# A change to a kernel

A Trainium2 kernel in raw Bass. Each change is traced through the code before it is run; then its result is given, and at the end why.

## The inputs

The reference program's inputs, by name, type and shape:

~~~text
x: float32 [4, 1024, 256]
ctx_1024: float32 [4, 77, 256]
mask_BxS2_bk0: bool [4, 77]
L0_attn_wq: float32 [1024, 256]
L0_attn_wk: float32 [1024, 256]
L0_attn_wv: float32 [1024, 256]
L0_attn_wo: float32 [256, 1024]
L0_xattn_Wq: float32 [256, 256]
L0_xattn_bq: float32 [256]
L0_xattn_Wkv: float32 [256, 512]
L0_xattn_bkv: float32 [512]
L0_xattn_Wo: float32 [256, 256]
L0_xattn_bo: float32 [256]
L0_ffn_w_red: float32 [256, 16]
L0_ffn_wg: float32 [8, 16]
L0_ffn_W1: float32 [8, 256, 512]
L0_ffn_b1: float32 [8, 512]
L0_ffn_W2: float32 [8, 512, 256]
L0_ffn_b2: float32 [8, 256]
L1_attn_W_qkv: float32 [256, 192]
L1_attn_b_qkv: float32 [192]
L1_attn_W_out: float32 [64, 256]
L1_attn_b_out: float32 [256]
L1_xattn_in_proj_weight: float32 [256, 768]
L1_xattn_in_proj_bias: float32 [768]
L1_xattn_out_proj_weight: float32 [256, 256]
L1_xattn_out_proj_bias: float32 [256]
L1_ffn_w_r: float32 [256, 1]
L1_ffn_b_r: float32 [1]
L1_ffn_W1: float32 [256, 1024]
L1_ffn_b1: float32 [1024]
L1_ffn_W2: float32 [1024, 256]
L1_ffn_b2: float32 [256]
~~~

## The kernel

This version passes the check below. Parts that the changes do not touch are left out, as marked.

~~~python
from contextlib import ExitStack
import concourse.bass as bass
from concourse import mybir
F32 = mybir.dt.float32
F32R = mybir.dt.float32r
BF16 = mybir.dt.bfloat16
I32 = mybir.dt.int32
ALU = mybir.AluOpType
ACT = mybir.ActivationFunctionType
AX = mybir.AxisListType
P = 128
D = 256
EPS = 1e-5
class Tally:
    def __init__(self, sems):
        self.sems = sems
# ... lines 17 to 20 left out
    def inc(self, name, n=1):
        self.count[name] = self.count.get(name, 0) + n
    def at(self, name, back=0):
        value = self.count.get(name, 0) - back
        if self.reg is not None and self.per.get(name, 0):
            assert value > 0 or self.mute, name
            return self.reg * self.per[name] + value
        return value
    def loop(self, eng, trips, body):
        start = dict(self.count)
        self.mute = True
        body(0)
        self.mute = False
        per = {k: v - start.get(k, 0) for k, v in self.count.items()}
        self.count = dict(start)
        with eng.Fori(0, trips) as reg:
            self.per, self.reg = per, reg
            body(reg)
        self.per = self.reg = None
        self.count = {k: start.get(k, 0) + trips * n for k, n in per.items()}
class Writer(Tally):
    def __init__(self, nc, eng, role, sems, weights=0):
        super().__init__(sems)
        self.nc, self.eng, self.role = nc, eng, role
        self.weights = weights
    def on(self, role):
        return self.role == role and not self.mute
    def wait(self, name, value):
        if isinstance(value, int) and value <= 0:
            return
        self.eng.wait_ge(self.sems[name], value)
# ... lines 52 to 59 left out
    def link(self, ins, name):
        if ins is not None:
            ins.then_inc(self.sems[name], 1)
        self.inc(name)
        if ins is not None:
            self.wait(name, self.at(name))
# ... lines 66 to 68 left out
        self.sems = []
# ... lines 70 to 78 left out
        self.sems.append(self.nc.alloc_semaphore(name=f"{self.tag}_{name}"))
        return self.sems[-1]
class Choice(Room):
    def __init__(self, nc, ctx, X, B, w_r, b_r, W1, b1, W2, b2):
        super().__init__(nc, ctx, "h")
        NT = X.shape[1]
        self.X, self.B, self.TB = X, B, NT // B
        self.S = S = self.TB * P
# ... lines 87 to 91 left out
        self.place = self.sb("place", [P, TB], I32)
# ... lines 93 to 106 left out
        self.before = self.sb("before", [P, TB + 1])
# ... lines 108 to 112 left out
        self.at = self.sb("at", [P, NT], I32)
# ... lines 114 to 120 left out
    def constants(self, eng):
# ... lines 122 to 124 left out
        eng.iota(self.place[:, :], [[P, self.TB]], base=0, channel_multiplier=1).then_inc(self.s["cst"], 1)
        eng.wait_ge(self.s["cst"], 4)
        eng.affine_select(out=self.trib[:, :], in_=self.trib[:, :], compare_op=ALU.is_ge, fill=0.0, base=-1,
                          pattern=[[1, P]], channel_multiplier=-1).then_inc(self.s["cst"], 1)
        eng.tensor_copy(self.li[:, :], self.place[:, :]).then_inc(self.s["cst"], 1)
# ... lines 130 to 136 left out
    def weigh(self, w, b, k):
# ... lines 138 to 140 left out
        if w.on("vector"):
# ... lines 142 to 144 left out
            w.eng.tensor_tensor(self.prod[:, :, :], self.X[:, t:t + 2, :], self.wrow[:, :].unsqueeze(1).to_broadcast([P, 2, D]),
                                ALU.mult).then_inc(self.s["pr"], 1)
            w.eng.wait_ge(self.s["pr"], n + 1)
# ... lines 148 to 192 left out
    def places(self, w, b):
        TB, k = self.TB, 5 * b
        cols = slice(b * TB, (b + 1) * TB)
        if w.on("vector"):
            w.eng.scalar_tensor_tensor(out=self.u[:, :], in0=self.li[:, :], scalar=self.before[:, TB:TB + 1],
                                       in1=self.before[:, 0:TB], op0=ALU.add, op1=ALU.subtract).then_inc(self.s["pd"], 1)
            w.eng.wait_ge(self.s["pd"], k + 1)
            w.eng.tensor_tensor(self.d0[:, :], self.before[:, 0:TB], self.u[:, :], ALU.subtract).then_inc(self.s["pd"], 1)
# ... lines 201 to 205 left out
            w.eng.tensor_copy(self.at[:, cols], self.dest[:, :]).then_inc(self.s["at"], 1)
# ... lines 207 to 227 left out
def layer0_self_attention(nc, x, wqT, wkT, wvT, woT, y):
    TOK = x.shape[0]
    HD = 64
    SEG = wqT.shape[1] // HD
    ROWS = SEG * HD
    GH = 4
    GT = GH * HD
    NG = TOK // GT
    KC = ROWS // P
    SCALE = HD ** -0.5
    RING = 4
    XB = 3
    with ExitStack() as ctx:
# ... lines 241 to 243 left out
        wvh, wvl = (m.sb(n, [P, 2, SEG * HD], F32R) for n in ("wvh", "wvl"))
        wo = m.sb("wo", [P, KC, D])
# ... lines 246 to 251 left out
        qhi, qlo, khi, klo = (m.sb(n, [P, 2, GH, 512], F32R) for n in ("qhi", "qlo", "khi", "klo"))
# ... lines 253 to 257 left out
        vd = m.sb("vd", [P, 2, KC, HD])
        pr = m.sb("pr", [P, RING, ROWS])
        total = m.sb("total", [P, 2, ROWS])
        nmax = m.sb("nmax", [P, 2, KC])
        nT = m.sb("nT", [KC, 2, P])
        rowmask = m.sb("rowmask", [KC, KC, P], mybir.dt.bfloat16)
# ... lines 264 to 267 left out
        oT = m.sb("oT", [P, 2, KC, P])
        res = m.sb("res", [P, 2, D])
        bst = m.sb("bst", [P, 2, 6])
        mv = m.sb("mv", [P, 2, 2])
# ... lines 272 to 275 left out
        idle = m.sb("idle", [1, 1])
        psS = m.ps("psS", [P, 2, 2, 512])
        psX = m.ps("psX", [P, 2, 512])
        psO = m.ps("psO", [P, 512])
        psM = m.ps("psM", [P, 512])
        names = ("cst", "cstv", "wq", "wk", "wv", "w", "x", "mi", "md", "ma", "xl", "wh", "wl", "mn", "ch", "a0", "a1", "b0", "b1", "bv", "mx", "mxr", "mt", "mb", "s", "e",
                 "ad", "pv", "nm", "rec", "ot", "var", "pl", "rstd", "y", "yo", "dv")
        sems = {n: m.sem(n) for n in names}
# ... lines 284 to 296 stand in the diff
            if w.on("sync"):
                row, slot = w.fixed(g % NG * GT), w.fixed(g % XB)
                w.waits(("var", w.at("var")), ("mi", w.at("mi")))
                w.eng.dma_start(xg[:, bass.ds(slot, 1), :, :],
                                x[bass.ds(row, GT), :].rearrange("(t p) c -> p t c", p=P)).then_inc(sems["x"], 16)
                w.eng.dma_start(xs[:, :, :], x[bass.ds(row, GT), :].rearrange("(t p) c -> p t c", p=P))\
                    .then_inc(sems["x"], 16)
            w.inc("x", 32)
# ... lines 305 to 309 left out
        def misc(w, what, G, buf, more=True, bank=None, back=(0, 0), fresh=False):
            kind = what[0]
            ps = psM if bank is None else bank
            if w.on("tensor"):
                w.wait("md", w.at("md", back[0]))
                w.wait("ma", w.at("ma", back[1]))
                if kind == "T":
# ... lines 317 to 321 left out
                elif kind in "QK":
# ... lines 323 to 329 left out
                elif kind == "V":
                    _, tt, c2 = what
                    w.wait("wl", 1)
                    w.wait("xl", w.at("xl"))
                    for n, (xp, wp) in enumerate(((xh, wvh), (xh, wvl), (xl, wvh))):
# ... lines 335 to 337 left out
                elif kind == "S":
                    w.wait("ad", w.at("ad", 3 if more else 0))
                    for q in range(2):
                        last = w.eng.matmul(ps[q * HD:(q + 1) * HD, :], ones[:, :], total[:, buf, q * 512:(q + 1) * 512],
                                            start=True, stop=True)
                elif kind == "O":
                    w.wait("w", 16)
                    w.wait("ot", w.at("ot"))
                    for c in range(KC):
                        last = w.eng.matmul(ps[:, 0:D], oT[:, buf, c, :], wo[:, c, :], start=c == 0, stop=c == KC - 1)
                last.then_inc(sems["mi"], 1)
            w.inc("mi")
            if kind == "T":
                if w.on("scalar"):
                    w.wait("mi", w.at("mi"))
                    w.wait("xl", w.at("xl"))
                    w.eng.activation(xT[:, :, :].rearrange("p a b -> p (a b)"), ps[:, :], ACT.Copy).then_inc(sems["ma"], 1)
                    w.eng.activation(xh[:, :, :].rearrange("p a b -> p (a b)"), ps[:, :], ACT.Copy).then_inc(sems["ma"], 1)
                if w.on("vector"):
                    w.wait("ma", w.at("ma", -2))
                    w.eng.tensor_tensor(xl[:, :, :].rearrange("p a b -> p (a b)"), xT[:, :, :].rearrange("p a b -> p (a b)"),
                                        xh[:, :, :].rearrange("p a b -> p (a b)").bitcast(F32), ALU.subtract).then_inc(sems["xl"], 1)
                w.inc("xl")
                w.inc("ma")
            elif kind in "QK":
# ... lines 363 to 365 left out
                def dst(t):
                    v = t[:, bass.ds(buf, 1), :, c * HD:(c + 1) * HD]
                    return v.rearrange("p b h t -> p (b h) t")
                if w.on("scalar"):
                    if what == ("Q", 0) and not fresh:
                        taken(w)
                    w.wait("mi", w.at("mi"))
                    w.eng.activation(dst(hi), src, ACT.Copy).then_inc(sems["ch"], 1)
                w.inc("ch")
                if w.on("vector"):
                    if what == ("Q", 0) and not fresh:
                        taken(w)
                    w.wait("ch", w.at("ch"))
                    w.eng.tensor_tensor(dst(lo), src, dst(hi).bitcast(F32), ALU.subtract).then_inc(sems["md"], 1)
            elif kind == "V":
                _, tt, c2 = what
                if w.on("scalar"):
                    w.wait("bv", w.at("bv"))
                    w.wait("mi", w.at("mi"))
                    w.eng.activation(vg[:, tt, c2 * 512:(c2 + 1) * 512], ps[:, :], ACT.Copy).then_inc(sems["ma"], 1)
            elif kind == "S":
                if w.on("vector"):
                    w.wait("mi", w.at("mi"))
                    w.eng.transpose(turned[:, :], ps[:, :]).then_inc(sems["md"], 1)
            elif kind == "O":
                if w.on("vector"):
                    w.wait("mi", w.at("mi"))
# ... lines 393 to 407 stand in the diff
                w.wait("var", w.at("var"))
                w.link(w.eng.tensor_tensor(rstd[:, buf, 0:1], mv[:, buf, 1:2], eps[:, :], ALU.add), "pl")
                w.link(w.eng.tensor_tensor(rstd[:, buf, 1:2], rstd[:, buf, 0:1], mhalf[:, :], ALU.pow), "pl")
                w.link(w.eng.tensor_tensor(rstd[:, buf, 2:3], mv[:, buf, 0:1], rstd[:, buf, 1:2], ALU.mult), "pl")
                w.eng.tensor_tensor(rstd[:, buf, 3:4], zero[:, :], rstd[:, buf, 2:3], ALU.subtract).then_inc(sems["rstd"], 1)
            else:
                w.inc("pl", 3)
            w.inc("rstd")
        def norm_out(w, G, buf):
            if w.on("scalar"):
                w.wait("rstd", w.at("rstd"))
                w.eng.activation(res[:, buf, :], res[:, buf, :], ACT.Identity, bias=rstd[:, buf, 3:4],
                                 scale=rstd[:, buf, 1:2]).then_inc(sems["y"], 1)
            w.inc("y")
            if w.on("sync"):
                row = w.fixed(G * GT + buf * P)
                w.waits(("y", w.at("y")))
                w.eng.dma_start(y[bass.ds(row, P), :], res[:, buf, :]).then_inc(sems["yo"], 16)
            w.inc("yo", 16)
        def build(w, gbuf, j, b):
            if w.on("sync"):
                gbuf = w.fixed(gbuf)
                w.waits(("md", w.at("md")), ("s", w.at("s")))
# ... lines 431 to 435 left out
            w.inc(f"a{b}", 8 * 16)
            w.inc(f"b{b}", 4 * 16)
        def build_v(w, j, b):
            if w.on("sync"):
                w.waits(("ma", w.at("ma")), ("pv", w.at("pv", 1)))
                tt, half = j // 2, j % 2
                for c2 in range(2):
                    w.eng.dma_start(vd[c2 * HD:(c2 + 1) * HD, b, :, :],
# ... lines 444 to 458 stand in the diff
            w.inc("mx")
            if w.on("vector"):
                w.wait("mx", w.at("mx"))
                w.eng.tensor_reduce(nmax[:, half, u:u + 1], psX[:, half, :], AX.X, ALU.max, negate=True)\
                    .then_inc(sems["mxr"], 1)
            w.inc("mxr")
        def max_rows(w, b):
            if w.on("tensor"):
                w.wait("mxr", w.at("mxr"))
                for half in range(2):
                    last = w.eng.transpose(psX[0:KC, 0, half * P:(half + 1) * P], nmax[:, half, :], ident[:, :])
                last.then_inc(sems["mt"], 1)
            w.inc("mt")
            if w.on("vector"):
# ... lines 473 to 485 stand in the diff
            if w.on("tensor"):
                if a == 0:
                    if kc == 0:
                        w.wait(f"b{b}", w.at(f"b{b}"))
                    w.wait("e", w.at("e", 1))
                elif kc == 0:
                    w.wait("mb", w.at("mb"))
                kt, qt = (kB, qB) if a else (kA, qA)
                for q in range(2):
                    last = w.eng.matmul(psS[:, half, q, :], kt[:, b, kc * P:(kc + 1) * P], qt[:, b, q * 512:(q + 1) * 512],
# ... lines 496 to 501 left out
            n = w.count.get("e", 0) % RING
            if w.on("scalar"):
                w.wait("s", w.at("s"))
                w.wait("pv", w.at("pv", {0: 3, 1: 2}.get(kc, 1 - kc % 2)))
                w.wait("ad", w.at("ad", 3 if kc in (0, 5, 6, 7) else 2))
                w.eng.activation(pr[:, n, :], psS[:, half, :, :].rearrange("p a b -> p (a b)"), ACT.Exp, scale=SCALE)\
                    .then_inc(sems["e"], 1)
            w.inc("e")
        def add_up(w, kc, buf):
            if kc == 0:
                return
            n = (w.count["e"] - 1) % RING
            if w.on("gpsimd"):
                w.wait("e", w.at("e"))
                if kc == 1:
# ... lines 517 to 519 left out
                first = pr[:, (n - 1) % RING, :] if kc == 1 else total[:, buf, :]
                w.eng.tensor_tensor(total[:, buf, :], first, pr[:, n, :], ALU.add).then_inc(sems["ad"], 1)
            w.inc("ad")
        def values(w, kc, b):
            n = w.count.get("pv", 0) % RING
            if w.on("tensor"):
                if kc == 0:
# ... lines 527 to 529 left out
                for q in range(2):
                    last = w.eng.matmul(psO[q * HD:(q + 1) * HD, :], vd[:, b, kc, :], pr[:, n, q * 512:(q + 1) * 512],
                                        start=kc == 0, stop=kc == KC - 1)
                last.then_inc(sems["pv"], 1)
            w.inc("pv")
        def take_out(w):
            if w.on("scalar"):
                w.wait("pv", w.at("pv"))
                w.wait("ot", w.at("ot"))
                w.eng.activation(oU[:, :], psO[:, :], ACT.Copy).then_inc(sems["nm"], 1)
            w.inc("nm")
        def turn_back(w):
            if w.on("vector"):
                w.wait("md", w.at("md"))
                w.wait("ot", w.at("ot"))
                w.link(w.eng.reciprocal(inv[:, :], turned[:, 0:512:32]), "dv")
                w.eng.transpose(rec[:, :], inv[:, :].unsqueeze(2).to_broadcast([P, 16, 32])).then_inc(sems["rec"], 1)
            else:
                w.inc("dv")
            w.inc("rec")
        def divide(w, j):
            if w.on("gpsimd"):
                w.wait("nm", w.at("nm"))
                w.wait("rec", w.at("rec"))
                w.eng.tensor_tensor(oT[:, j // 2, :, (j % 2) * HD:(j % 2 + 1) * HD],
# ... lines 555 to 590 stand in the diff
                        if old and kc == 5:
                            divide(w, (j - 1) % GH)
                    if p == 1:
                        piece("1")
                    if p in (1, 2):
                        values(w, 2 * p - 2, b)
                        values(w, 2 * p - 1, b)
                        if p == 1 and old:
                            misc(w, ("S",), G, (j + 1) % 2)
                        if p == 1 and more:
                            build_v(w, (j + 1) % GH, nb)
                    if p == 2:
                        under = piece("2")
                        if w.on("tensor") and (j, "2b") in SLOTS:
                            w.wait("mxr", w.at("mxr"))
                        piece("2b", bank=psX[:, 1, :], under=under)
                for kc in range(KC - 4, KC):
                    values(w, kc, b)
# ... lines 609 to 622 stand in the diff
            banks = [psS[:, i // 2, i % 2, :] for i in range(4)] + [psX[:, i, :] for i in range(2)] + [psM[:, :]]
            load_x(w, 0)
# ... lines 625 to 660 stand in the diff
        @block.sync
        def _(eng):
            w = walk(Writer(nc, eng, "sync", sems, weights=16))
            w.wait("yo", w.at("yo"))
        @block.gpsimd
        def _(eng):
            make_identity(eng, ident, sems["cst"])
            eng.memset(mhalf[:, :], -0.5).then_inc(sems["cst"], 1)
            eng.memset(eps[:, :], EPS).then_inc(sems["cst"], 1)
# ... lines 670 to 672 left out
            eng.affine_select(out=rowmask[:, :, :], in_=rowmask[:, :, :], compare_op=ALU.not_equal, fill=1.0, base=0,
                              pattern=[[-1, KC], [0, P]], channel_multiplier=1).then_inc(sems["cst"], 1)
# ... lines 675 to 677 left out
        def _(eng):
# ... lines 679 to 681 left out
            eng.wait_ge(sems["cstv"], 3)
            eng.memset(kB[0:KC, :, :].bitcast(F32), 1.0).then_inc(sems["cstv"], 1)
            eng.wait_ge(sems["cst"], 7)
            walk(Writer(nc, eng, "vector", sems))
        @block.scalar
        def _(eng):
            for t, src, n in ((wq, wqT, "wq"), (wk, wkT, "wk"), (pr[:, 0:2, :], wvT, "wv")):
                eng.dma_start(t if n == "wv" else t[:, :, :], src.rearrange("(a p) o -> p a o", p=P)).then_inc(sems[n], 16)
# ... lines 690 to 697 stand in the diff
            eng.wait_ge(sems["cst"], 2)
            eng.wait_ge(sems["cstv"], 4)
            walk(Writer(nc, eng, "tensor", sems))
def cross_attention(nc, tag, X, y, kv, w_q, b_q, w_k, b_k, w_v, b_v, w_o, b_o, mask, hall=None):
    B, TK, _ = kv.shape
    NT = X.shape[1]
    H, HD, R, NQ = 16, 16, 32, 4
    BT = 512
# ... lines 706 to 709 left out
    RB = 3
    NS = 16 * (4 if mask is not None else 3)
    K4 = NQ * TK
    with ExitStack() as ctx:
        m = Room(nc, ctx, tag)
        wq, wk = (m.sb(n, [P, 2, NQ * P]) for n in ("wq", "wk"))
        wv, wo = (m.sb(n, [P, 2, D]) for n in ("wv", "wo"))
# ... lines 717 to 735 left out
        E = m.sb("E", [TK, 2, NQ, BT])
# ... lines 737 to 741 left out
        res = m.sb("res", [P, 2, 2, D])
        bst = m.sb("bst", [P, 2, 2, 6])
        mv = m.sb("mv", [P, 2, 2, 2])
# ... lines 745 to 748 left out
        idle = m.sb("idle", [1, 1])
        psS = m.ps("psS", [P, NQ, 512])
        psO = m.ps("psO", [P, 512])
        psM = m.ps("psM", [P, RB, 512])
        names = ("cst", "cstv", "x", "cx", "wk", "wq", "wv", "wo", "mi", "m0", "m1", "m2", "k", "kf", "kb", "qr", "qm", "s",
                 "ex", "pv", "tk", "dv", "ot", "xb", "var", "pl", "rstd", "y")
        sems = {n: m.sem(n) for n in names}
        block = ctx.enter_context(nc.Block())
        came = {}
        def bank(w):
            return w.count.get("mi", 0) % RB
        def turn_context(w, cc):
            k = bank(w)
            if w.on("tensor"):
                w.wait(f"m{k}", w.at(f"m{k}"))
                w.wait("cx", 16)
                for b in range(B):
                    last = w.eng.transpose(psM[:, k, b * TK:(b + 1) * TK], cx[:, b, cc * P:(cc + 1) * P], ident[0:TK, 0:TK])
                last.then_inc(sems["mi"], 1)
            w.inc("mi")
            if w.on("scalar"):
                w.wait("mi", w.at("mi"))
                w.eng.activation(cxT[:, cc, :], psM[:, k, 0:B * TK], ACT.Copy).then_inc(sems[f"m{k}"], 1)
            w.inc(f"m{k}")
            came["cx", cc] = (f"m{k}", w.at(f"m{k}"))
        def turn_mask(w):
# ... lines 775 to 781 left out
            if w.on("vector"):
                w.wait("mi", w.at("mi"))
                w.eng.tensor_copy(mb[:, :], psM[0:TK, k, 0:B * P:P]).then_inc(sems[f"m{k}"], 1)
# ... lines 785 to 816 left out
        def context_values(w, half):
            k = bank(w)
            if w.on("tensor"):
                w.wait("wv", 32)
# ... lines 821 to 828 left out
            if w.on("vector"):
                w.wait("wv", 32)
# ... lines 831 to 874 left out
        def largest(w, n, c, tt):
            b = n // BB
            k = bank(w)
            if w.on("tensor"):
                if n == 0 and tt == 0:
                    w.wait("kb", 4 * c + 4)
                w.wait("qr", 4 * n + c + 1)
                w.wait(f"m{k}", w.at(f"m{k}"))
                w.eng.matmul(psM[:, k, 0:K4], qR[:, n % 2, c, tt * P:(tt + 1) * P],
                             kblk[:, c, b, :, :].rearrange("p i k -> p (i k)"), start=True, stop=True).then_inc(sems["mi"], 1)
            w.inc("mi")
            if w.on("vector"):
                w.wait("mi", w.at("mi"))
                w.eng.tensor_reduce(nmx[:, tt, 4 * c:4 * c + 4], psM[:, k, 0:K4].rearrange("p (i k) -> p i k", k=TK), AX.X, ALU.max,
                                    negate=True).then_inc(sems[f"m{k}"], 1)
            w.inc(f"m{k}")
            came["max", tt] = (f"m{k}", w.at(f"m{k}"))
        def turn_max(w, n):
# ... lines 893 to 900 left out
            if w.on("scalar"):
                w.wait("mi", w.at("mi"))
                w.wait("qm", w.at("qm"))
                w.eng.activation(nT[:, :], psM[0:H, k, :], ACT.Copy).then_inc(sems[f"m{k}"], 1)
# ... lines 905 to 962 left out
        def add_bias(w, n, half):
            if w.on("gpsimd"):
                if n == 0 and half == 0:
                    w.wait("wo", 32)
                w.wait("var", w.at("var", 1))
# ... lines 968 to 971 left out
        def outputs(w, n, half):
# ... lines 973 to 985 left out
            if w.on("vector"):
# ... lines 987 to 996 left out
                w.eng.bn_aggr(mv[:, half, 1, :], bst[:, half, 1, :]).then_inc(sems["var"], 1)
# ... lines 998 to 1001 left out
            if w.on("gpsimd"):
                if n or half:
                    w.wait("y", w.at("y"))
                w.wait("var", w.at("var"))
# ... lines 1006 to 1008 left out
                w.eng.tensor_tensor(rstd[:, half, 3, :], zero[:, :], rstd[:, half, 2, :], ALU.subtract).then_inc(sems["rstd"], 1)
# ... lines 1010 to 1019 left out
        def rank(w, b):
            k = bank(w)
            if w.on("tensor"):
                w.wait(f"m{k}", w.at(f"m{k}"))
                hall.rank(w, b, psM[:, k, :]).then_inc(sems["mi"], 1)
            w.inc("mi")
            if w.on("vector"):
                w.wait("mi", w.at("mi"))
                w.eng.tensor_copy(hall.before[:, :], psM[:, k, 0:hall.TB + 1]).then_inc(sems[f"m{k}"], 1)
# ... lines 1029 to 1152 left out
        def _(eng):
# ... lines 1154 to 1157 left out
            eng.dma_start(wv[:, :, :], w_v.rearrange("(a p) o -> p a o", p=P)).then_inc(sems["wv"], 16)
            eng.dma_start(bv[:, :], b_v.partition_broadcast(P)).then_inc(sems["wv"], 16)
# ... lines 1160 to 1214 left out
def sort_by_expert(nc, X, xT, w_red, wg, score, pos, rows, xs):
    NT = X.shape[1]
    E, G = wg.shape
# ... lines 1218 to 1220 left out
    with ExitStack() as ctx:
# ... lines 1222 to 1236 left out
        first = m.sb("first", [P, E])
# ... lines 1238 to 1247 left out
        at = m.sb("at", [P, NT, E])
# ... lines 1249 to 1260 left out
        sems = {n: m.sem(n) for n in names}
# ... lines 1262 to 1272 left out
        def turn(w, k):
# ... lines 1274 to 1283 left out
            if w.on("scalar") and on_scalar(k):
                w.wait("tr", k + 1)
                w.eng.activation(dst, src, ACT.Copy).then_inc(sems["xa"], 1)
# ... lines 1287 to 1289 left out
        def shrink(w, s):
# ... lines 1291 to 1300 left out
            if w.on("scalar"):
                w.wait("r", s + 1)
                w.eng.activation(xr[:, s, :], psR[:, s, :], ACT.Copy).then_inc(sems["re"], 1)
# ... lines 1304 to 1317 left out
        def _(eng):
            eng.wait_ge(sems["wz"], 1)
            eng.dma_start(wr[:, :, 0:G], w_red.rearrange("(a p) g -> p a g", p=P)).then_inc(sems["w"], 16)
# ... lines 1321 to 1327 left out
        def _(eng):
            make_identity(eng, ident, sems["cst"])
            eng.memset(half[:, :], 0.5).then_inc(sems["cst"], 1)
            for e in range(E):
                eng.memset(first[:, e:e + 1], float(E - e)).then_inc(sems["cst"], 1)
# ... lines 1333 to 1350 left out
        def _(eng):
            eng.preload_act_table(ACT.Exp)
            w = Writer(nc, eng, "scalar", sems)
            for k in range(PAIRS):
                turn(w, k)
                if k == PAIRS // 2:
                    w.wait("nt", 1)
                    eng.activation(wnT[:, :], psW[:, 0:E], ACT.Copy).then_inc(sems["nte"], 1)
# ... lines 1359 to 1381 left out
        def _(eng):
# ... lines 1383 to 1398 left out
            w.link(eng.tensor_copy(nums[:, :], ints[:, :]), "dv")
            w.wait("l", 8)
            logit = psT[:, :, 0:NT // 4 * E].rearrange("p q (t e) -> p q t e", e=E)
            w.link(eng.tensor_reduce(mx[:, :].rearrange("p (q t) -> p q t", q=4), logit, AX.X, ALU.max), "dv")
            eng.tensor_tensor(lg[:, :, :].rearrange("p (q t) e -> p q t e", q=4), logit,
                              spread(mx).rearrange("p (q t) e -> p q t e", q=4), ALU.subtract).then_inc(sems["lgd"], 1)
            w.wait("lgd", 1)
            w.link(eng.tensor_scalar(hit0[:, :, :], lg[:, :, :], 0.0, None, ALU.is_equal), "dv")
            w.link(eng.tensor_tensor(hit1[:, :, :], hit0[:, :, :], first[:, :].unsqueeze(1).to_broadcast([P, NT, E]), ALU.mult), "dv")
            w.link(eng.tensor_reduce(hm[:, :], hit1[:, :, :], AX.X, ALU.max), "dv")
            eng.tensor_tensor(hit[:, :, :], hit1[:, :, :], spread(hm), ALU.is_equal).then_inc(sems["hit"], 1)
            w.wait("ex", 1)
            w.link(eng.tensor_reduce(sm[:, :], ex[:, :, :], AX.X, ALU.add), "dv")
            w.link(eng.reciprocal(score[:, :], sm[:, :]), "dv")
            w.wait("mm", 1)
            w.link(eng.tensor_copy(tot[:, :, :].rearrange("p t e -> p (t e)"), psR[:, 0, 0:NT * E]), "dv")
            w.link(eng.tensor_copy(scan[:, 0, 0:1, :], tot[:, 0:1, :]), "dv")
            w.link(eng.tensor_tensor(scan[:, 0, 1:, :], tot[:, 1:, :], tot[:, 0:NT - 1, :], ALU.add), "dv")
            k, reach = 0, 2
            while reach < NT:
                eng.tensor_copy(scan[:, 1 - k, 0:reach, :], scan[:, k, 0:reach, :]).then_inc(sems["dv"], 1)
                w.inc("dv")
                w.link(eng.tensor_tensor(scan[:, 1 - k, reach:, :], scan[:, k, reach:, :], scan[:, k, 0:NT - reach, :], ALU.add), "dv")
# ... lines 1422 to 1424 left out
            w.link(eng.tensor_reduce(tiles[:, :], over[:, :, :], AX.X, ALU.add), "dv")
            w.link(eng.tensor_copy(ends[:, 0:1], tiles[:, 0:1]), "dv")
            for e in range(1, E):
                w.link(eng.tensor_tensor(ends[:, e:e + 1], ends[:, e - 1:e], tiles[:, e:e + 1], ALU.add), "dv")
            w.link(eng.tensor_tensor(base[:, :], ends[:, :], tiles[:, :], ALU.subtract), "dv")
            w.link(eng.tensor_scalar(base[:, :], base[:, :], float(P), None, ALU.mult), "dv")
            w.link(eng.tensor_tensor(at[:, :, :], scan[:, k, :, :], tot[:, :, :], ALU.subtract), "dv")
# ... lines 1432 to 1434 left out
            w.link(eng.tensor_tensor(at[:, :, :], at[:, :, :], base[:, :].unsqueeze(1).to_broadcast([P, NT, E]), ALU.add), "dv")
            w.link(eng.tensor_tensor(at[:, :, :], at[:, :, :], hit[:, :, :], ALU.mult), "dv")
            w.link(eng.tensor_reduce(posf[:, :], at[:, :, :], AX.X, ALU.add), "dv")
# ... lines 1438 to 1440 left out
            w.link(eng.tensor_reduce(rowf[:, :, 1], past[:, :, :], AX.X, ALU.add), "dv")
            w.link(eng.tensor_scalar(rowf[:, :, 1], rowf[:, :, 1], float(E - 1), None, ALU.min), "dv")
            w.link(eng.tensor_scalar(rowf[:, :, 0], rowf[:, :, 1], float(P), nums[:, NJ + NT:], ALU.mult, ALU.add), "dv")
            w.link(eng.tensor_copy(rows[:, :, :], rowf[:, :, :]), "dv")
            w.wait("pos", 1)
def chosen_mlp(nc, X, hall, back, out):
    B, TB, S, KEEP = hall.B, hall.TB, hall.S, hall.KEEP
# ... lines 1448 to 1450 left out
    GR = 4
    with ExitStack() as ctx:
# ... lines 1453 to 1460 left out
        res = m.sb("res", [P, 2, GR, D])
        bst = m.sb("bst", [P, 2, GR, 6])
        mv = m.sb("mv", [P, 2, GR, 2])
        rs = m.sb("rs", [P, 2, 2, GR])
        nb = m.sb("nb", [P, 2, GR])
        mhalf = m.sb("mhalf", [P, 1])
        eps = m.sb("eps", [P, 1])
        idle = m.sb("idle", [1, 1])
# ... lines 1469 to 1474 left out
        sems = {n: m.sem(n) for n in names}
        block = ctx.enter_context(nc.Block())
        def rank(w, b):
# ... lines 1478 to 1480 left out
            if w.on("vector"):
                w.wait("rk", b - 1)
                w.eng.tensor_copy(hall.before[:, :], psP[:, 0:TB + 1]).then_inc(sems["cp"], 1)
# ... lines 1484 to 1489 left out
        def turn(w, b):
# ... lines 1491 to 1497 left out
            for cc in range(2):
                if w.on("scalar"):
                    w.wait("tr", b + 1)
                    w.eng.activation(xT[:, cc, b * KEEP:(b + 1) * KEEP], psT[:, cc, :], ACT.Copy).then_inc(sems["xt"], 1)
# ... lines 1502 to 1516 left out
        def down(w, b, i):
# ... lines 1518 to 1532 left out
            if w.on("sync"):
                w.wait("od", n + 1)
                w.eng.dma_start(back[b][i * P:(i + 1) * P, :], ob[:, b % 2, i, :]).then_inc(sems[f"st{b}"], 16)
# ... lines 1536 to 1543 left out
        def pick(w, b, t):
            n = b * TB + t
            if w.on("scalar"):
                w.eng.wait_ge(hall.s["sel"], 2 * b + 2)
                w.wait(f"g{t}", 16 * (b + 1))
                w.eng.activation(og[:, t, :], og[:, t, :], ACT.Copy, scale=hall.sel[:, n:n + 1]).then_inc(sems["pk"], 1)
        def add(w, b, k, pair):
            q = (2 * b + k) % 2
            first = b * TB + k * GR
            if w.on("vector"):
# ... lines 1554 to 1560 left out
                for i in (2 * pair, 2 * pair + 1):
                    w.wait("sum", first + i + 1)
                    w.eng.bn_stats(bst[:, q, i, :], res[:, q, i, :]).then_inc(sems["bn"], 1)
                if pair:
                    w.wait("var", first)
                    w.wait("bn", first + GR)
                    w.eng.memset(idle[:, :], 0.0)
                    for i in range(GR):
                        w.eng.bn_aggr(mv[:, q, i, :], bst[:, q, i, :]).then_inc(sems["var"], 1)
        def root(w, b, k):
            q = (2 * b + k) % 2
            if w.on("gpsimd"):
                w.wait("var", (2 * b + k + 1) * GR)
                w.wait("y", (2 * b + k - 1) * GR)
                w.link(w.eng.tensor_tensor(rs[:, q, 0, :], mv[:, q, :, 1], eps[:, :].to_broadcast([P, GR]), ALU.add), "pl")
                w.eng.tensor_tensor(rs[:, q, 1, :], rs[:, q, 0, :], mhalf[:, :].to_broadcast([P, GR]), ALU.pow)\
                    .then_inc(sems["rstd"], 1)
        def shift(w, b, k):
            q = (2 * b + k) % 2
            if w.on("vector"):
                w.wait("rstd", 2 * b + k + 1)
                w.eng.scalar_tensor_tensor(out=nb[:, q, :], in0=mv[:, q, :, 0], scalar=-1.0, in1=rs[:, q, 1, :],
                                           op0=ALU.mult, op1=ALU.mult).then_inc(sems["nb"], 1)
        def normed(w, b, k):
            q = (2 * b + k) % 2
            row = (b * TB + k * GR) * P
            if w.on("scalar"):
                w.wait("nb", 2 * b + k + 1)
# ... lines 1589 to 1714 left out
def layer1_self_attention(nc, X, xT, w_qkv, b_qkv, w_out, b_out, B):
    NT = X.shape[1]
    TB = NT // B
    S = TB * P
    HD = w_out.shape[0]
    KC = S // P
    SCALE = HD ** -0.5
    NW = 16 * 7
    with ExitStack() as ctx:
# ... lines 1724 to 1735 left out
        pr = m.sb("pr", [P, 2, S])
# ... lines 1737 to 1745 left out
        res = m.sb("res", [P, 2, 2, D])
        bst = m.sb("bst", [P, 2, 2, 6])
        mv = m.sb("mv", [P, 2, 2, 2])
# ... lines 1749 to 1752 left out
        idle = m.sb("idle", [1, 1])
        psS = m.ps("psS", [P, 2, 2, 512])
# ... lines 1755 to 1758 left out
        sems = {n: m.sem(n) for n in names}
        block = ctx.enter_context(nc.Block())
        came = {}
        def bank(w):
# ... lines 1763 to 1833 left out
        def largest(w, b, u):
            k, d = bank(w), b % 2
            if w.on("tensor"):
                if u == 0:
                    w.wait(*came["q", b])
                    w.wait(*came["k", b, 0])
                    w.wait(*came["k", b, 1])
                w.wait(f"m{k}", w.at(f"m{k}"))
                w.eng.matmul(psX[:, k, :], qA[:, d, (u // 2) * P:(u // 2 + 1) * P], kA[:, d, (u % 2) * 512:(u % 2 + 1) * 512],
                             start=True, stop=True).then_inc(sems["mi"], 1)
            w.inc("mi")
            if w.on("vector"):
                w.wait("mi", w.at("mi"))
                w.eng.tensor_reduce(mxs[:, u // 2, u % 2:u % 2 + 1], psX[:, k, :], AX.X, ALU.max).then_inc(sems[f"m{k}"], 1)
            w.inc(f"m{k}")
# ... lines 1849 to 1853 left out
                w.link(w.eng.tensor_reduce(mall[:, :], mxs[:, :, :], AX.X, ALU.max), "dv")
                w.link(w.eng.tensor_scalar(m16[:, 0:KC], mall[:, :], -1.0, None, ALU.mult), "dv")
# ... lines 1856 to 1905 left out
        def divide(w, b):
            if w.on("scalar"):
                w.wait("pv", w.at("pv"))
                w.wait("ot", w.at("ot"))
                w.eng.activation(oU[:, :], psO[:, :, :].rearrange("p a b -> p (a b)"), ACT.Copy).then_inc(sems["nm"], 1)
# ... lines 1911 to 1920 left out
        def add_bias(w, b, i):
            if w.on("gpsimd"):
                w.wait("var", w.at("var", 1))
# ... lines 1924 to 1927 left out
        def outputs(w, b, i):
# ... lines 1929 to 1937 left out
            if w.on("vector"):
# ... lines 1939 to 1948 left out
                w.eng.bn_aggr(mv[:, h, 1, :], bst[:, h, 1, :]).then_inc(sems["var"], 1)
# ... lines 1950 to 1953 left out
            if w.on("gpsimd"):
                w.wait("y", 2 * (b * TB // 2 + i - 1))
                w.wait("var", w.at("var"))
# ... lines 1957 to 1959 left out
                w.eng.tensor_tensor(rstd[:, h, 3, :], zero[:, :], rstd[:, h, 2, :], ALU.subtract).then_inc(sems["rstd"], 1)
# ... lines 1961 to 2066 left out
        def _(eng):
# ... lines 2068 to 2070 left out
            for off in (0, KC):
                eng.affine_select(out=rowmask[:, :, :], in_=rowmask[:, :, :], compare_op=ALU.not_equal, fill=1.0,
                                  base=-off, pattern=[[-1, KC], [0, P]], channel_multiplier=1).then_inc(sems["cst"], 1)
# ... lines 2074 to 2101 left out
def expert_mlps(nc, xs, rows, W1, b1, W2, b2, os):
    E, _, H = W1.shape
    NJ = rows.shape[1]
    HC = H // P
    SLOTS = 4
# ... lines 2107 to 2109 left out
    with ExitStack() as ctx:
# ... lines 2111 to 2116 left out
        at = m.sb("at", [P, SLOTS, 2], I32)
# ... lines 2118 to 2121 left out
        idle = m.sb("idle", [1, 1])
# ... lines 2123 to 2126 left out
        sems = {n: m.sem(n) for n in ("cst", "w", "x0", "x1", "w0", "w1", "w2", "w3", "cp", "id", "tr", "xt", "h", "he", "o", "od", "st0", "st1")}
# ... lines 2128 to 2134 left out
        def fetch(w, j, slot):
            if w.on("gpsimd"):
# ... lines 2137 to 2141 left out
                w.eng.tensor_tensor(idle[:, :], one[:, :], one[:, :], ALU.add).then_inc(sems["id"], 1)
# ... lines 2143 to 2164 left out
        def up(w, slot, ahead=0):
            par = slot % 2
            if w.on("tensor"):
                w.wait(f"w{slot}", w.at(f"w{slot}"))
                w.wait("xt", w.at("xt", ahead))
# ... lines 2170 to 2203 left out
        def tile(w, j, slot, left=SLOTS):
# ... lines 2205 to 2251 left out
def add_experts(nc, X, xT, score, pos, os, hall):
    NT = X.shape[1]
    GR = 4
    NG = NT // GR
    with ExitStack() as ctx:
# ... lines 2257 to 2259 left out
        res = m.sb("res", [P, 2, GR, D])
        bst = m.sb("bst", [P, 2, GR, 6])
        mv = m.sb("mv", [P, 2, GR, 2])
        rs = m.sb("rs", [P, 2, 2, GR])
        nb = m.sb("nb", [P, 2, GR])
        mhalf = m.sb("mhalf", [P, 1])
        eps = m.sb("eps", [P, 1])
        idle = m.sb("idle", [1, 1])
        psT = m.ps("psT", [P, 4, 512])
        names = ["cst", "sum", "bn", "var", "pl", "rstd", "nb", "y", "tr", "xa", "xv"] + [f"g{t}" for t in range(NT)]
        sems = {n: m.sem(n) for n in names}
# ... lines 2271 to 2275 left out
        def add(w, j):
            q = j % 2
            if w.on("vector"):
                w.wait("y", (j - 1) * GR)
                for i in range(GR):
# ... lines 2281 to 2284 left out
                    if i:
                        w.wait("sum", t)
                        w.eng.bn_stats(bst[:, q, i - 1, :], res[:, q, i - 1, :]).then_inc(sems["bn"], 1)
                w.wait("sum", (j + 1) * GR)
                w.eng.bn_stats(bst[:, q, GR - 1, :], res[:, q, GR - 1, :]).then_inc(sems["bn"], 1)
                w.wait("var", j * GR)
                w.wait("bn", (j + 1) * GR)
                w.eng.memset(idle[:, :], 0.0)
                for i in range(GR):
                    w.eng.bn_aggr(mv[:, q, i, :], bst[:, q, i, :]).then_inc(sems["var"], 1)
        def root(w, j):
            q = j % 2
            if w.on("gpsimd"):
                w.wait("var", (j + 1) * GR)
                w.wait("y", (j - 1) * GR)
                w.link(w.eng.tensor_tensor(rs[:, q, 0, :], mv[:, q, :, 1], eps[:, :].to_broadcast([P, GR]), ALU.add), "pl")
                w.eng.tensor_tensor(rs[:, q, 1, :], rs[:, q, 0, :], mhalf[:, :].to_broadcast([P, GR]), ALU.pow)\
                    .then_inc(sems["rstd"], 1)
        def shift(w, j):
            q = j % 2
            if w.on("vector"):
                w.wait("rstd", j + 1)
                w.eng.scalar_tensor_tensor(out=nb[:, q, :], in0=mv[:, q, :, 0], scalar=-1.0, in1=rs[:, q, 1, :],
                                           op0=ALU.mult, op1=ALU.mult).then_inc(sems["nb"], 1)
        def normed(w, j):
            q = j % 2
            if w.on("scalar"):
                w.wait("nb", j + 1)
# ... lines 2313 to 2315 left out
        def turn(w, j):
            for h in range(2):
                bank = 2 * (j % 2) + h
# ... lines 2319 to 2329 left out
                if h == 0 and w.on("scalar"):
                    w.wait("tr", n + 1)
                    w.eng.activation(dst, src, ACT.Copy).then_inc(sems["xa"], 1)
# ... lines 2333 to 2381 left out
def two_layers(nc, a, out):
    B, TK, _ = a["ctx"].shape
    TOK = a["x"].shape[0]
    NT = TOK // P
    E = a["L0_ffn_W1"].shape[0]
# ... lines 2387 to 2422 left out
    for n, (wq, bq, wk, bk, wv, bv, wo, bo) in cross.items():
# ... lines 2424 to 2445 left out
~~~

## The check

Each version is built for the chip and then run in the instruction-level simulator with its race detector on. The run must end, and the outputs must be finite and agree with the reference within bounds. A version can fail by a data race, a semaphore race, a deadlock, NaN or inf, wrong values, a read of memory that it has not written, or a refusal by the build. The simulator fills memory that was never written with NaN and refuses most reads of bytes that still belong to an earlier tile. The race detector takes semaphore waits and drains, with what follows from them, as order. Queue order serves between TensorE's matmuls and transposes, except in the row-tile case below; on another engine it does not order a compute instruction's write after an earlier compute instruction's read, whatever the distance. It also counts as data races, when nothing orders them, two engines on one PSUM bank and 32-partition quadrant, reads included; two matmuls from different row tiles of one tiling mode into one bank and quadrant; and two Pool instructions in which different Q7 cores both read or both write the same 16 partitions, the cores being counted from each operand's start partition. A wait on an engine's compute instruction covers its earlier compute instructions. Most reads of SBUF or PSUM bytes last written under another tensor's name are refused, padding included.

## Change 1, to the kernel above

~~~diff
--- before.py
+++ after.py
@@ -284,13 +284,13 @@
         block = ctx.enter_context(nc.Block())
         def task_list():
             slots = dict(zip(PLACES, QK, strict=True))
-            slots[0, "3"] = slots[2, "3b"] = ("O",)
+            slots[0, "3d"] = slots[2, "3b"] = ("O",)
             slots[2, "3"] = ("T",)
             for n, place in enumerate(((0, "k6"), (1, "k1"), (2, "k6"), (2, "k7"))):
                 slots[place] = ("V", n // 2, n % 2)
             return slots
         QK = [("Q", c) for c in range(KC)] + [("K", c) for c in range(KC)]
-        PLACES = [(3, "1"), (3, "3"), (3, "3b"), (3, "3c"), (3, "3d"), (0, "1"), (0, "3b"), (0, "3c"),
+        PLACES = [(3, "1"), (3, "3"), (3, "3b"), (3, "3c"), (3, "3d"), (0, "1"), (0, "3"), (0, "3b"),
                   (1, "1"), (1, "3"), (1, "3b"), (1, "3c"), (1, "3d"), (2, "1"), (2, "2"), (2, "2b")]
         SLOTS = task_list()
         def load_x(w, g):
@@ -393,15 +393,16 @@
                     w.wait("yo", w.at("yo"))
                     xr = xg[:, bass.ds(G % XB, 1), buf, :].rearrange("p a c -> p (a c)")
                     w.eng.tensor_tensor(res[:, buf, :], ps[:, 0:D], xr, ALU.add).then_inc(sems["md"], 1)
-                    w.wait("md", w.at("md", -1))
-                if w.on("vector"):
-                    w.link(w.eng.bn_stats(bst[:, buf, :], res[:, buf, :]), "dv")
-                    w.eng.memset(idle[:, :], 0.0)
-                    w.eng.bn_aggr(mv[:, buf, :], bst[:, buf, :]).then_inc(sems["var"], 1)
-                else:
-                    w.inc("dv")
-                w.inc("var")
             w.inc("ma" if kind in "TV" else "md")
+        def moments(w, buf):
+            if w.on("vector"):
+                w.wait("md", w.at("md"))
+                w.link(w.eng.bn_stats(bst[:, buf, :], res[:, buf, :]), "dv")
+                w.eng.memset(idle[:, :], 0.0)
+                w.eng.bn_aggr(mv[:, buf, :], bst[:, buf, :]).then_inc(sems["var"], 1)
+            else:
+                w.inc("dv")
+            w.inc("var")
         def root(w, buf):
             if w.on("gpsimd"):
                 w.wait("y", w.at("y"))
@@ -444,15 +445,14 @@
                                     vg[half * HD:(half + 1) * HD, tt, c2 * 512:(c2 + 1) * 512]
                                     .rearrange("p (k d) -> p k d", d=HD)).then_inc(sems["bv"], 16)
             w.inc("bv", 2 * 16)
-        def largest(w, i, b, back=(0, 0)):
+        def largest(w, i, b, back=None):
             u, half = i // 2, i % 2
             if w.on("tensor"):
                 if i == 0:
                     w.wait(f"a{b}", w.at(f"a{b}"))
                     w.wait("mn", w.at("mn"))
-                if i in (0, 13):
-                    w.wait("md", w.at("md", back[0]))
-                    w.wait("ma", w.at("ma", back[1]))
+                if back is not None:
+                    w.wait("md", w.at("md", back))
                 w.wait("mxr", w.at("mxr", 1))
                 w.eng.matmul(psX[:, half, :], qA[:, b, u * P:(u + 1) * P], kA[:, b, half * 512:(half + 1) * 512],
                              start=True, stop=True).then_inc(sems["mx"], 1)
@@ -473,13 +473,15 @@
                 w.wait("mt", w.at("mt"))
                 w.link(w.eng.tensor_copy(nT[:, 0, :], psX[0:KC, 0, 0:P]), "dv")
                 w.eng.tensor_tensor(nT[:, 1, :], nT[:, 0, :], psX[0:KC, 0, P:2 * P], ALU.min).then_inc(sems["mn"], 1)
-                w.wait("mn", w.at("mn", -1))
+            else:
+                w.inc("dv")
+            w.inc("mn")
+        def masked(w, b):
+            if w.on("vector"):
+                w.wait("mn", w.at("mn"))
                 w.eng.tensor_tensor(qB[0:KC, b, :].rearrange("p (u q) -> p u q", q=P),
                                     nT[:, 1, :].unsqueeze(1).to_broadcast([KC, KC, P]), rowmask[:, :, :], ALU.mult)\
                     .then_inc(sems["mb"], 1)
-            else:
-                w.inc("dv")
-            w.inc("mn")
             w.inc("mb")
         def scores(w, kc, b, a):
             half = kc % 2
@@ -555,36 +557,48 @@
                                     oU[:, :].rearrange("p (c t) -> p c t", t=HD),
                                     rec[:, :].rearrange("p (c t) -> p c t", t=HD), ALU.mult).then_inc(sems["ot"], 1)
             w.inc("ot")
-        def group(w, G, first=False, last=False):
+        def group(w, G, first=False, left=2):
+            last = left == 0
             for j in range(GH):
                 more = not (last and j == GH - 1)
                 b, nb = j % 2, (j + 1) % 2
                 old = not (first and j == 0)
                 def step(i):
-                    if more:
-                        before = SLOTS.get(((j - 1) % GH, "3d")) if i == 0 else None
-                        largest(w, i, nb, back=(int(before is not None and before[0] in "QK"), int(before == ("T",))))
+                    if not more:
+                        return
+                    before = (j - 1) % GH
+                    back = None
+                    if (i == 0 and (before, "3c") in SLOTS) or (i == 1 and (before, "3c") not in SLOTS):
+                        back = int((before, "3d") in SLOTS and not (first and j == 1))
+                    if i == 13 and (j, "2b") in SLOTS:
+                        back = 0
+                    largest(w, i, nb, back)
                 def piece(where, bank=None, under=(0, 0)):
                     task = SLOTS.get((j, where))
-                    if task is None or (last and task[0] != "O") or (not old and task[0] == "O"):
+                    ahead = 2 if task == ("T",) or j == 3 else 1
+                    if task is None or (not old if task[0] == "O" else ahead > left):
                         return under
                     if task[0] == "O":
                         misc(w, task, G - (j == 0), 1 if j == 0 else 0, bank=bank, back=under)
                     else:
-                        ahead = 2 if task[0] == "T" or j == 3 else 1
                         misc(w, task, G + ahead, (G + ahead) % 2, bank=bank, back=under)
-                    return (under[0], under[1] + 1) if task[0] in "TV" else (under[0] + 1, under[1])
+                    return under[0] + int(task[0] in "QKO"), under[1] + {"T": 2, "V": 1}.get(task[0], 0)
                 for p in range(KC // 2):
                     for kc in (2 * p, 2 * p + 1):
                         scores(w, kc, b, 0)
                         step(2 * kc)
                         scores(w, kc, b, 1)
                         add_up(w, kc, j % 2)
-                        if kc == 2 and j % 2 == 1 and not (first and j == 1):
+                        outs = j % 2 == 1 and not (first and j == 1)
+                        if outs and kc == 2:
+                            root(w, 1 if j == 1 else 0)
+                        if outs and kc == 5:
                             norm_out(w, G - (j == 1), 1 if j == 1 else 0)
                         if kc == KC - 1 and not (last and j >= 2):
                             build(w, (G + (j + 2) // GH) % 2, (j + 2) % GH, b)
                         step(2 * kc + 1)
+                        if outs and kc == 1:
+                            moments(w, 1 if j == 1 else 0)
                         piece(f"k{kc}")
                         if old and kc == 4:
                             turn_back(w)
@@ -609,14 +623,17 @@
                 take_out(w)
                 if more:
                     max_rows(w, nb)
+                rest_first = left > 0 and SLOTS.get((j, "3"), ("T",))[0] in "QK"
+                if more and not rest_first:
+                    masked(w, nb)
                 first_d, first_a = under = piece("3")
+                if more and rest_first:
+                    masked(w, nb)
                 under = piece("3b", bank=psX[:, 1, :], under=under)
                 if w.on("tensor") and (j, "3c") in SLOTS:
                     w.wait("mn", w.at("mn"))
                 under = piece("3c", bank=psX[:, 0, :], under=under)
                 piece("3d", under=(under[0] - first_d, under[1] - first_a))
-                if j % 2 == 0 and old:
-                    root(w, 1 if j == 0 else 0)
                 if j == 1 and not last:
                     load_x(w, G + 2)
         def walk(w):
@@ -625,36 +642,45 @@
             misc(w, ("T",), 0, 0)
             load_x(w, 1)
             for i in range(2 * KC):
+                if i == KC and w.on("scalar"):
+                    w.wait("wv", 16)
+                    w.eng.activation(wvh[:, :, :], pr[:, 0:2, :], ACT.Copy).then_inc(sems["wh"], 1)
+                if i == KC and w.on("vector"):
+                    w.wait("wv", 16)
+                    w.wait("wh", 1)
+                    w.eng.tensor_tensor(wvl[:, :, :], pr[:, 0:2, :], wvh[:, :, :].bitcast(F32), ALU.subtract)\
+                        .then_inc(sems["wl"], 1)
                 misc(w, ("QK"[i // KC], i % KC), 0, 0, bank=banks[i % 7], back=(min(i, 6), 0), fresh=True)
             build(w, 0, 0, 0)
             build(w, 0, 1, 1)
-            if w.on("vector"):
-                w.wait("wh", 1)
-                w.wait("wv", 16)
-                w.eng.tensor_tensor(wvl[:, :, :], pr[:, 0:2, :], wvh[:, :, :].bitcast(F32), ALU.subtract)\
-                    .then_inc(sems["wl"], 1)
             for tt in range(2):
                 for c2 in range(2):
                     misc(w, ("V", tt, c2), 0, 0, bank=banks[2 * tt + c2], back=(0, 2 * tt + c2))
             build_v(w, 0, 0)
-            misc(w, ("T",), 1, 1)
             if w.role == "tensor":
                 w.wait("md", w.at("md"))
-                w.wait("ma", w.at("ma"))
+            ahead = [t for t, place in zip(QK, PLACES, strict=True) if place[0] == 3]
             for i in range(2 * KC):
                 largest(w, i, 0)
+                if i == 3:
+                    misc(w, ("T",), 1, 1)
+                if i >= 5 and i % 2 and ahead:
+                    n = (i - 5) // 2
+                    misc(w, ahead.pop(0), 1, 1, bank=psS[:, n // 2, n % 2, :] if n < 4 else psM[:, :], back=(min(n, 4), 0),
+                         fresh=True)
             max_rows(w, 0)
-            for n, (i, task) in enumerate((i, t) for i, t in enumerate(QK) if PLACES[i][0] == 3):
-                misc(w, task, 1, 1, bank=psS[:, n // 2, n % 2, :] if n < 4 else psM[:, :], back=(min(n, 4), 0), fresh=True)
+            masked(w, 0)
             if w.role == "tensor":
                 w.wait("md", w.at("md"))
             group(w, 0, first=True)
-            w.loop(w.eng, NG - 2, lambda i: group(w, i + 1))
-            group(w, NG - 1, last=True)
+            w.loop(w.eng, NG - 3, lambda i: group(w, i + 1))
+            group(w, NG - 2, left=1)
+            group(w, NG - 1, left=0)
             misc(w, ("S",), NG - 1, 1, more=False)
             turn_back(w)
             divide(w, GH - 1)
             misc(w, ("O",), NG - 1, 1)
+            moments(w, 1)
             root(w, 1)
             norm_out(w, NG - 1, 1)
             return w
@@ -690,8 +716,6 @@
             eng.dma_start(wo[:, :, :], woT.rearrange("(c p) e -> p c e", p=P)).then_inc(sems["w"], 16)
             eng.preload_act_table(ACT.Exp)
             eng.wait_ge(sems["cstv"], 4)
-            eng.wait_ge(sems["wv"], 16)
-            eng.activation(wvh[:, :, :], pr[:, 0:2, :], ACT.Copy).then_inc(sems["wh"], 1)
             walk(Writer(nc, eng, "scalar", sems))
         @block.tensor
         def _(eng):
~~~

### Trace

**Step 1, inventory.**
- Hunk 1: the buf 1 "O" slot moves from (0,"3") to (0,"3d"). Q6 and Q7 move to (0,"3") and (0,"3b"), so (0,"3c") is empty.
- Hunk 2: `bn_stats`/`bn_aggr` become `moments` (md, dv, var; res, bst, mv, idle).
- Hunk 3: `largest` takes one `back`, and its ma wait is gone (psX).
- Hunk 4: the qB write becomes `masked` (mn, mb, nT, qB).
- Hunk 5: `left` replaces `last`. `step`, `piece` and the places of root and norm_out change.
- Hunk 6: `masked` goes around piece "3", and root leaves the tail. `load_x` keeps its guard.
- Hunk 7: the wvh/wvl split moves to i == 8. T(1) and the five ahead Q tasks are interleaved with `largest`. The loop has NG-3 trips, then groups with left=1 and left=0.
- Hunk 8: the wv wait and wvh write leave the scalar block.

**Step 2, slots.** The 16 places zip with Q0..Q7 and K0..K7. j=3 holds Q0..Q4, j=0 holds Q5 at "1", Q6 at "3", Q7 at "3b", j=1 holds K0..K4, and j=2 holds K5..K7. T stays at (2,"3"), O at (2,"3b") and (0,"3d"). No key collides. O at (0,"3d") needs the divide of the old j=3, which is issued at j=0, kc=5. `w.wait("ot", w.at("ot"))` covers it.

**Step 3, moments.** Does `md` at its call cover the residual add? In j=1 it runs at kc=1 before piece k1, so the last md is the O at (0,"3d"). In j=3 the last md is the O at (2,"3b"), as "3c" and "3d" are absent at j=2. The wait is full in both cases. Reuse of bst and mv is held by the chain var → rstd → y → yo, which vector waits for in O. In the first group j=1 is excluded from `outs` and its O is excluded too. The tail calls `moments(w, 1)` before root.

**Step 4, root and norm_out.** Moments come at kc=1, root at kc=2, norm_out at kc=5. Root waits y from the previous norm_out, then var; scalar waits rstd; sync waits y. The next O comes after kc=5 of this j, so its yo wait names a store already issued. No cycle appears.

**Step 5, psX in `largest`.** After j=3 or j=1 the last pieces are 3b (bank 1), 3c (bank 0) and 3d (psM). At i=0 back=1 leaves out only 3d. After j=0, 3b used bank 1 and 3d is O; i=1 has half 1 and back=1, or 0 in the first group where O is absent. After j=2, O in bank 1 is the last md, and i=1 waits with back 0. Bank 0 at i=0 was last read by `max_rows`, closed by the mn wait. Piece 2b falls between i=11 and i=13; i=13 waits md in full when j=2. Is the dropped ma wait missed? Scalar reads psX only for Q/K, and vector's md follows ch, so md covers that read.

**Step 6, psM and under.** At j=0: piece 3 gives (1,0), 3b gives (2,0), and 3d gets (1,0), which waits for piece 3's md. At j=2, T gives (0,2), matching its two ma increments, and O uses psX, so it needs neither. At j=1 and j=3, 3d gets (2,0), leaving out only 3b and 3c.

**Step 7, masked.** Vector waits mn and then writes qB. Tensor waits mb before the first a=1 scores. nT is next written after mt, whose transposes follow those scores on tensor, so the read of nT[:,1] is ordered. With rest_first true, piece 3 on vector needs only scalar and tensor work that does not need mb, so there is no cycle.

**Step 8, prologue.** wvh waits wv, wvl waits wv and wh, V waits wl, and exp writes to pr come behind scores that follow V. T(1) at i=3 waits md and ma in full, so the four V evacuations of psS are over before Q0 at i=5 writes psS. For n=0..4, md back 0..4 always resolves to the base count, and each n has its own bank; n=4 uses psM, whose T readers are covered by ma back 0. xh rewritten by T(1) waits for mi, behind the V matmuls. Tensor waits md again before group 0.

**Step 9, tail groups.** Group G loads x for G+2 at j=1 under `if j == 1 and not last`, and T(G+2) follows at j=2.
- Group 0: load 2, T(2).
- Last loop trip, G=NG-3, left=2: load NG-1, T(NG-1), since ahead 2 is not above left.
- Group NG-2, left=1: `last` is False, so `load_x(w, NG)` issues two DMAs, into slot NG % 3 of xg and into xs, and counts 32 on x. T has ahead=2 > 1 and is skipped, and so are the j=3 Q tasks.
- Group NG-1, left=0: no load, and no T, Q, K or V; only O and S run.

Who then waits for those last 32 increments? O's vector branch waits mi and yo only; O's tensor branch waits w and ot, plus md and ma. Sync's last wait is `w.wait("yo", w.at("yo"))`. Before the change, group NG-2 ran inside the loop with T(NG), the consumer of the data in xs. That consumer is gone while its producer stays. T's lines 317 to 321 are left out, so its x wait is not visible, but no T remains after the load in either case.

**Step 10, does anything else order the load?** The later yo stores leave from the same sync queue. The Trainium skill's DMA page says completion is not FIFO per issuing engine and that only the full semaphore count means all data landed. The yo wait is on the stores' count, not on x, and may prove nothing about the x DMAs. At the end of the layer `ExitStack` gives back xg, xs and the semaphores. `Room` collects them in `self.sems`; the lines that dispose of them are left out. If they are cleared there, the clear may be unordered against the +16s on x. If not, the next layer's tensors over xg or xs may be unordered against the DMA writes.

**Step 11, weighing.** Slots, banks, moments, masked and the prologue all close. One fault remains: group NG-2 launches an x load that nobody awaits. The semaphore disposal at the end of the layer is met before any new tensor writes those bytes, so a semaphore race is the likelier first report, with a data race next. A pass remains possible if the unseen closing code waits for outstanding DMAs. The forecast is a failure by semaphore race on x.

Verdict before the run: it fails with a semaphore race (chance of passing: 36 in 100).

### Result

The version passed the check. It also gave the right result on a Trainium2 chip.

## Why change 1 passed

A near version failed with a data race:

~~~text
PsumBankConflict: PSUM bank conflict (core 0): PE WRITE(a_psX) and the earlier Activation READ(a_psX) both use PSUM bank 5, partitions 0-31, and nothing orders them: the earlier instruction is Activation instruction #47 and engine PE is only synchronized with Activation instructions through #46.
Prior Instruction I-2625 : ACT Activation wait:S[a_mi]>=31 out=[dt.float32r@a_qhi_set+2496:[[4096, 128], [512, 4], [1, 64]]] in=[dt.float32@a_psX_set+512:[[1024, 128], [1, 256]], 0, 1, 0] func=ActivationFunctionType.Copy  update:S[a_ch]++1
[cut]
~~~

From that version to this one:

~~~diff
--- before.py
+++ after.py
@@ -570,5 +570,5 @@
                     back = None
                     if (i == 0 and (before, "3c") in SLOTS) or (i == 1 and (before, "3c") not in SLOTS):
-                        back = int((before, "3d") in SLOTS)
+                        back = int((before, "3d") in SLOTS and not (first and j == 1))
                     if i == 13 and (j, "2b") in SLOTS:
                         back = 0
~~~

The new slot layout makes the place most likely to break `largest` writing `psX[:, 1, :]` early in j = 1 of the first group. With (0,"3c") empty, the wait falls on i = 1. In a normal group, O at (0,"3d") adds the last `md`, so `back` = 1 skips only that and still covers Q7's, taken from `psX[:, 1, :]` at "3b". In the first group O is absent (`not old`), so Q7's `md` is the last. `not (first and j == 1)` sets `back` to 0, and tensor waits for it in full. Vector's `md` follows `ch`, so scalar's read is covered too.

The near version lacks that term. Its message fits: `mi` counts T 1, Q/K 16, V 4, T 1, five ahead Q, then Q5, V, Q6, Q7 = 31, the value waited for. The output offset 2496 = 2048 + 7 × 64 is Q7 in `qhi` buffer 1, and the input starts at +512, psX half 1. PE was synchronized only through #46, while the read is #47.

The rule is the check's, and the skill's PSUM page agrees: two engines on one bank and quadrant must be ordered, reads included. The page reports wrong data and status 1004 on a chip. The near version's chip result is not run.

The trace in hindsight. Steps 10 and 11 went wrong. The load in group NG-2 under `if j == 1 and not last` does lose its T consumer, so that observation stands. But the race it forecast was not shown: step 9 itself lists only a `yo` wait on sync and no later `T`, and no printed line clears `x` or names `xs` or the loaded slot of `xg` afterwards (the later O tasks read the other two slots). Step 10 built it on assumed semaphore disposal and assumed reuse of the memory, both taken as unordered, then step 11 called the first the likelier report. The passing run reported nothing there.

Step 5 closed the real risk, but its sentence "back=1 leaves out only 3d" is too wide. With left = 1 the Q tasks of j = 3 are skipped, and with left = 0 the K tasks of j = 1. There the omitted `md` is S's, whose reader uses psM, so psX stays safe.

To carry over. When a wait leaves out the last n increments, recount them for the first and last groups, where a conditional task may be absent and the omitted increment belongs to another bank. Forecast a data race from an unawaited DMA only after naming a second access that nothing orders after it. Forecast a race from an unawaited DMA only after naming the second access, wait or clear in printed code.
